# A change to a kernel

A Trainium2 kernel in raw Bass. Each change is traced through the code before it is run; then its result is given, and at the end why.

## The inputs

From the reference program:

~~~python
kernel_name = 'mk_vit_tower_d2_tok_img768_r4_1c9512'
~~~

The reference program's inputs, by name, type and shape:

~~~text
x: float32 [16, 3, 96, 96]
L0_tok_W_proj: float32 [192, 768]
L0_tok_b_proj: float32 [192]
L0_attn_gamma: float32 [192]
L0_attn_beta: float32 [192]
L0_attn_w_qkv: float32 [192, 2304]
L0_attn_w_out: float32 [768, 192]
L0_attn_b_out: float32 [192]
L0_ffn_w_in: float32 [1024, 192]
L0_ffn_g_in: float32 [192]
L0_ffn_w_out: float32 [192, 512]
L0_ffn_g_out: float32 [512]
L1_attn_qkv_weight: float32 [576, 192]
L1_attn_q_bias: float32 [192]
L1_attn_v_bias: float32 [192]
L1_attn_proj_weight: float32 [192, 192]
L1_attn_proj_bias: float32 [192]
L1_attn_ttt_lr_weight: float32 [12, 1, 192]
L1_attn_ttt_lr_bias: float32 [12, 1]
L1_attn_ttt_norm_weight: float32 [12, 16]
L1_attn_ttt_norm_bias: float32 [12, 16]
L1_attn_W1: float32 [12, 16, 16]
L1_attn_b1: float32 [12, 1, 16]
L1_ffn_gate_w: float32 [8, 192]
L1_ffn_w13: float32 [8, 1024, 192]
L1_ffn_w2: float32 [8, 192, 512]
L1_ffn_norm_w: float32 [8, 192]
~~~

## The kernel

This version passes the check below. Parts that the changes do not touch are left out, as marked.

~~~python
import math
from contextlib import ExitStack
import numpy as np
import concourse.bass as bass
from concourse import mybir
F32, F16, U32 = mybir.dt.float32, mybir.dt.float16, mybir.dt.uint32
ALU, ACT, AX = mybir.AluOpType, mybir.ActivationFunctionType, mybir.AxisListType
B, NP, D = 16, 36, 192
T = B * NP
CPP = 768
KC = CPP // 128
NT = -(-T // 128)
# ... lines 13 to 41 left out
ROWS = {}
# ... lines 43 to 45 left out
    ROWS[_name] = (_at, _n)
    _at += _n
NROW = _at
def rows_of(i):
    return min(128, T - 128 * i)
def tower(nc, d, out):
    ctx = ExitStack()
    with ctx:
        def sb(name, shape, dt=F32):
            return ctx.enter_context(nc.sbuf_tensor(name, shape, dt))
        def sem(name):
            return ctx.enter_context(nc.semaphore(name))
        bank = [ctx.enter_context(nc.psum_tensor(f"bank{i}", [128, 512], F32)) for i in range(8)]
# ... lines 59 to 123 left out
        def weight_parts(n, rows=HF):
# ... lines 125 to 160 left out
        xnT1 = sb("xnT", [HF + 1, 2, TT * TR])
        xnT = xnT1[0:HF, :, :]
        xnp1 = xnT1[:, :, :].rearrange("p j n -> p (j n)").bitcast(F16).rearrange("p (x j n) -> p x j n", x=2, j=2)
        xnp = xnp1[0:HF]
        rows = sb("rows", [128, NROW])
        def row(name, r=128):
            o, n = ROWS[name]
            return rows[0:r, o:o + n]
        cols = sb("cols", [HF, 10])
        nw = sb("nw", [128, 2, E])
        idf, idh = sb("idf", [128, 128]), sb("idh", [128, 128], F16)
# ... lines 172 to 181 left out
        wide = arena[:, KC * T:KC * T + 4 * FH]
# ... lines 183 to 190 left out
        wpj = sb("wpj", [HF, 2, D])
        gateT = sb("gateT", [HF, 2, E])
        st, mv = sb("st", [128, NT, 6]), sb("mv", [128, NT, 2])
# ... lines 194 to 201 left out
        bdw2 = row("b_proj", HF + 1).rearrange("p (j n) -> p j n", j=2)
        halves = row("vb", HF + 1).rearrange("p (h c) -> p h c", c=TD // 2)
        gam2, b1c = row("b_out", TR), row("b1", TR)
# ... lines 205 to 208 left out
        ones, nmagic, pmagic = sb("ones", [128, 1]), sb("nmagic", [128, 1]), sb("pmagic", [128, 1])
        kw = sb("kw", [128, NT])
        free = [sem(f"bank{i}_evacuated") for i in range(8)]
        full = [sem(f"bank{i}_filled") for i in range(8)]
        dve_s, act_s, pool_s = sem("dve_step"), sem("act_step"), sem("pool_step")
        ln_arg, ln_pow, ln_x = sem("ln_arg"), sem("ln_pow"), sem("ln_x")
        ld = {}
        def loaded(name):
            name = "tables" if name in TABLES else name
            if name not in ld:
                ld[name] = sem(f"loaded_{name}")
            return ld[name]
        zeroed = sem("zeroed")
# ... lines 222 to 227 stand in the diff
        w_scaled, w_rounded = sem("weight_scales"), sem("weights_rounded")
        bdw1_done = sem("bdw1_done")
        bdw2_done, bias_rows = sem("bdw2_done"), sem("bias_rows")
        expert_loaded = [sem(f"expert{e}_loaded") for e in range(E)]
        negated = sem("expert_hi_negated")
        x_hi, x_lo, wv_hi, wv_lo, wqk_negated, wo_negated = (sem(n) for n in (
            "patch_hi", "patch_lo", "wv_hi", "wv_lo", "wqk_high_negated", "wo_high_negated"))
        wk_lo, wq_lo, wo_lo = (sem(n) for n in ("wk_low_added", "wq_low_added", "wo_low_added"))
        xn_hi, xn_lo, q_hi, k_hi, v_hi, p_hi, p_lo, ao_hi = (sem(n) for n in (
            "xn_hi", "xn_lo", "q_hi", "k_hi", "v_hi", "p_hi", "p_lo", "ao_hi"))
        tt_sq, tt_var, tt_sqrt, tt_sig, tt_g = (sem(n) for n in (
            "ttt_square", "ttt_var", "ttt_sqrt", "ttt_sigmoid", "ttt_grad"))
        tw_hi, tw_lo, x1_hi = (sem(n) for n in ("ttt_weight_hi", "ttt_weight_lo", "ttt_x_hi"))
        z_squared, e_done, o_done = (sem(n) for n in ("ttt_z_squared", "ttt_rstd_spread", "ttt_out"))
        mk_done, lam, ex1, cw_done, xs_f, xs_hi, xs_done = (sem(n) for n in (
            "mask_done", "logit_gap", "gap_exp", "cw_done", "xs_scaled", "xs_hi", "xs_lo"))
        oh_done, oht_done, z_hi, act_hi, act_lo, yp_done = (sem(n) for n in (
            "onehot", "onehotT", "z_hi", "act_hi", "act_lo", "y_split"))
        cleared, placed, x_stored, picked, tok_done, tok_rows, sw_done, y_scaled = (sem(n) for n in (
            "scratch_cleared", "zero_made", "x_rows_stored", "choices_onehot", "tokens_marked", "token_rows",
            "slot_weights", "y_weighted"))
        summed = [sem(f"rows_added_to_sum{k}") for k in range(2)]
        sum_loaded = [sem(f"sum{k}_loaded") for k in range(2)]
        zr_loaded = [sem(f"rows_of_expert{e}_loaded") for e in range(E)]
        fin, stored = sem("output_ready"), sem("output_stored")
        use, count = {}, [0] * 8
        ring = [0, list(range(8))]
        def plan(*key, at=None):
# ... lines 256 to 258 left out
            use[key] = (at, count[at])
            count[at] += 1
        for i in range(NT):
            plan("embed", i)
        for i in range(NT):
            plan("xnT", i)
# ... lines 265 to 280 left out
        for n in range(2):
            for key in ("B", "Y", "A"):
                for t in range(3 * n, 3 * n + 3):
                    plan(key, t)
# ... lines 285 to 328 left out
        def at_bank(*key):
            return bank[use[key][0]]
        def claim(eng, *key):
            b, n = use[key]
            if n:
                eng.wait_ge(free[b], n)
            return bank[b]
        def wait_full(eng, *key):
            b, n = use[key]
            eng.wait_ge(full[b], n + 1)
            return bank[b]
        def wait_evac(eng, *key):
            b, n = use[key]
            eng.wait_ge(free[b], n + 1)
        def fills(ins, *key):
            ins.then_inc(full[use[key][0]], 1)
        def frees(ins, *key):
            ins.then_inc(free[use[key][0]], 1)
# ... lines 347 to 355 left out
            def then(self, ins):
                self.do(ins)
                self.settle()
        def expert_high(pool, e):
# ... lines 360 to 363 left out
            if e == E - 1:
                wait_full(pool, "proj", NT - 1)
            nc.gpsimd.dma_start(w13p[e][:, 0], d["w13"][:, e]).then_inc(expert_loaded[e], 16)
            nc.gpsimd.dma_start(w2p[e][:, 0], d["w2"][:, e]).then_inc(expert_loaded[e], 16)
        def negate_high(act, e):
            act.wait_ge(expert_loaded[e], 32)
            nc.scalar.activation(w13p[e][:, 1], w13p[e][:, 0], ACT.Copy, scale=-1.0).then_inc(negated, 1)
            nc.scalar.activation(w2p[e][:, 1], w2p[e][:, 0], ACT.Copy, scale=-1.0).then_inc(negated, 1)
# ... lines 372 to 374 left out
            nc.gpsimd.dma_start(w2p[e][:, 1], d["w2"][:, e], accum_op=ALU.add).then_inc(expert_loaded[e], 16)
        block = ctx.enter_context(nc.Block())
        @block.sync
        def _(sp):
            def load(dst, name, src=None):
                sp.dma_start(dst, d[name] if src is None else src).then_inc(loaded(name), 16)
            for k in range(KC):
                sp.dma_start(xraw[:, k, :], d["xT"][:, k, :]).then_inc(loaded(f"x{k}"), 16)
# ... lines 383 to 389 stand in the diff
            load(wqkvraw[:, :, WV_AT:], "wv", d["wqkv"][:, :, WV_AT:])
            sp.wait_ge(loaded("wk"), 16)
            sp.wait_ge(loaded("wq"), 16)
            load(rows[:, 0:o], "rows", d["rows"][0:o].partition_broadcast(128))
            load(rows[:, o + n:], "rows", d["rows"][o + n:].partition_broadcast(128))
            load(stage13, "w_in")
            load(stage2[:], "w_out2")
            for name, t in [("tri", tri), ("iota", iota), ("iota8", iota8), ("slot", slot),
                            ("tid", tid),
                            ("bmask", bmask), ("hsel", hsel), ("bd", bd), ("nw", nw), ("wvT", wb[0:HF, :, D:2 * D]),
                            ("wkn", wkn), ("w1s", w1s), ("wpj", wpj), ("gateT", gateT)]:
                load(t if name == "wvT" else t[:], name)
            load(wa[:], "wa")
            load(wb[0:HF, :, 2 * D:], "lrT")
            o, n = ROWS["lrb"]
            load(wb[HF:HF + 1, 0, 2 * D:], "lrT", d["rows"][o:o + n].partition_broadcast(1))
# ... lines 406 to 419 left out
            for k in range(2):
                sp.dma_start(y_sum[k].rearrange("(i p) d -> p i d", p=128),
                             zero[:, 0:D].unsqueeze(1).broadcast_to([128, NT + 1, D])).then_inc(cleared, 16)
# ... lines 423 to 435 left out
                sp.wait_ge(fin, i + 1)
                sp.dma_start(out[128 * i:128 * i + r, :], h[0:r, i, :]).then_inc(stored, 16)
            sp.wait_ge(stored, 16 * NT)
        @block.tensor
        def _(pe):
            mm, tr = nc.tensor.matmul, nc.tensor.transpose
            def warmed(n, bk=at_bank("xnT", 2)):
# ... lines 443 to 451 stand in the diff
                pe.wait_ge(x_lo, 2 * k + 2)
                for i in range(NT):
# ... lines 454 to 460 stand in the diff
            def x_transposed(key, ln, tiles=range(NT)):
                pe.wait_ge(loaded("idf"), 16)
                for i in tiles:
                    r = rows_of(i)
                    bk = claim(pe, key, i)
                    pe.wait_ge(ln_x, NT * ln + i + 1)
                    for j in range(2):
                        ins = tr(bk[0:HF, 128 * j:128 * j + r], xc[0:r, i, HF * j:HF * j + HF], idf[0:r, 0:r])
                    fills(ins, key, i)
            for i in range(NT):
                x_transposed("xnT", 0, (i,))
                if i < 2:
                    warmed(3)
                elif i != 3:
                    warmed(3 if i == 2 else 5, claim(pe, "v", 0, 0))
            pe.wait_ge(wv_lo, 1)
            for i in range(NT):
                r = rows_of(i)
                pe.wait_ge(xn_lo, i + 1)
                for c in range(2):
                    bk = claim(pe, "v", i, c)
                    for n, (a_, w_) in enumerate(PARTS):
                        for j in range(2):
                            ins = mm(bk[0:r, 0:384], x16[:, a_, j, 128 * i:128 * i + r],
                                     wqkv[:, w_, j, 1536 + 384 * c:1536 + 384 * c + 384], start=n + j == 0, stop=n == 2 and j == 1)
                    fills(ins, "v", i, c)
            def weight_sums():
                bk = claim(pe, "wmean")
                pe.wait_ge(wq_part, 2)
                pe.wait_ge(zeroed, 1)
                mm(bk[:, 0:1], ones[0:HF, :].broadcast_to([HF, 128]), wsum[0:HF, 0:1], start=True, stop=True)
                ins = mm(bk[:, 1:2], ones[:, :].broadcast_to([128, 128]), wsum[:, 1:2], start=True, stop=True)
                fills(ins, "wmean")
            def keys_queries(hp, n):
                for key, o, (c0, c1) in (("k", AH * AD, KCOLS[n]), ("q", 0, QCOLS[n])):
                    bk = claim(pe, key, hp, n)
                    pe.wait_ge(wk_lo if key == "k" else wq_lo, 16)
                    for m, (a_, w_) in enumerate(PARTS):
                        for j in range(2):
                            ins = mm(bk[:, 0:c1 - c0], wqkv[:, w_, j, o + 128 * hp:o + 128 * hp + 128],
                                     x16[:, a_, j, c0:c1], start=m + j == 0, stop=m == 2 and j == 1)
                    fills(ins, key, hp, n)
            def output_projection(i):
# ... lines 504 to 506 left out
                bk = claim(pe, "wo", i)
                for hp in range(HP):
                    for n, (a_, w_) in enumerate(PARTS):
                        ins = mm(bk[0:r, 0:D], aoT[:, a_, hp, 128 * i:128 * i + r], woT[:, w_, hp, :],
                                 start=hp + n == 0, stop=hp == HP - 1 and n == 2)
                fills(ins, "wo", i)
            def scores(p):
# ... lines 514 to 517 left out
                bk = claim(pe, "S", p)
# ... lines 519 to 542 left out
            def state_kernels(key, kernels, ready, n):
                bk = claim(pe, key)
                pe.wait_ge(ready, n)
                pe.wait_ge(loaded("wkn"), 16)
# ... lines 547 to 596 left out
            def keep_awake(n):
                for _ in range(n):
                    mm(bank[IDLE][:, :], idh[:, :], tri[:, 0:1].broadcast_to([128, 512]), start=True, stop=True)
            pe.wait_ge(free[IDLE], idle_from)
            pe.wait_ge(loaded("tri"), 16)
# ... lines 602 to 671 left out
            def ttt_linear(grp):
                for key, w, x, o, n in (("B", wb16, xnp1, 0, 2 * D), ("Y", wb16, xnp1, 2 * D, D + TH), ("A", wa16, xnp, D, D)):
                    for t in range(3 * grp, 3 * grp + 3):
# ... lines 675 to 679 left out
                        fills(ins, key, t)
            def state_queries(jo, n):
                bk = claim(pe, "Q", jo, n)
                for m, (a_, w_) in enumerate(PARTS):
                    for j in range(2):
                        ins = mm(bk[0:HF, 0:288], wa16[:, w_, j, HF * jo:HF * jo + HF], xnp[:, a_, j, 288 * n:288 * n + 288],
# ... lines 686 to 689 left out
            def weight_gradient(t):
                pe.wait_ge(tt_g, t // 3 + 1)
                wait_evac(pe, "A", t)
                for j in range(2):
                    bk = claim(pe, "gW", t, j)
                    for b in range(G3):
                        ins = mm(bk[0:HF + 1, HF * b:HF * b + HF], Km[:, G3 * t + b, j, :], GG[:, t, HF * j:HF * j + HF],
                                 start=True, stop=True)
                    fills(ins, "gW", t, j)
            def new_state(u):
# ... lines 700 to 706 left out
                bk = claim(pe, "Z", u)
                for j in range(2):
                    mm(bk[0:HF, TR * j:TR * j + TR], bdw1[:, j, :], q32[:, j, TR * u:TR * u + TR], start=True, stop=False)
                    images = min(G3, B - G3 * u)
                    for b in range(images):
                        c = TR * u + NP * b
                        ins = mm(bk[0:HF, TR * j + NP * b:TR * j + NP * b + NP], Wt[:, u % 2, j, HF * b:HF * b + HF],
                                 q32[:, j, c:c + NP], start=False, stop=b == images - 1)
                fills(ins, "Z", u)
            def state_norm(n):
                bk = claim(pe, "var", n)
                for t in range(3):
                    pe.wait_ge(z_squared, 3 * n + t + 1)
                    for j in range(2):
                        ins = mm(bk[0:TR, TH * t:TH * t + TH], sqf[:, t, j, :], hsel[:, j, :], start=j == 0, stop=j == 1)
                fills(ins, "var", n)
            state_queries(0, 0)
            pe.wait_ge(loaded("tables"), 16 * len(TABLES))
# ... lines 725 to 733 left out
            keep_awake(2)
            state_norm(0)
            for t in range(3, TT):
                weight_gradient(t)
            new_state(3)
            new_state(4)
            keep_awake(1)
# ... lines 741 to 748 stand in the diff
                    for t in range(3):
# ... lines 750 to 763 stand in the diff
                wait_evac(pe, "x2T", i)
                bk = at_bank("logits")
                for j in range(2):
                    ins = mm(bk[0:r, E * i:E * i + E], xnT[:, j, 128 * i:128 * i + r], gateT[:, j, :], start=j == 0, stop=j == 1)
                if i == NT - 1:
                    fills(ins, "logits")
            pe.wait_ge(loaded("gateT"), 16)
            claim(pe, "logits")
            for i in range(NT):
                x_transposed("x2T", 2, (i,))
                keep_awake(2)
# ... lines 775 to 777 left out
            keep_awake(10)
            bk = claim(pe, "pos")
            pe.wait_ge(mk_done, 1)
            pe.wait_ge(loaded("tables"), 16 * len(TABLES))
            for i in range(NT):
                r = rows_of(i)
                for k in range(i + 1):
                    ins = mm(bk[0:r, E * i:E * i + E], (tri if k == i else ones16)[0:rows_of(k), 0:r],
                             mk16[0:rows_of(k), k, :], start=k == 0, stop=k == i)
            fills(ins, "pos")
            keep_awake(15)
            def rows_transposed(e):
                pe.wait_ge(zr_loaded[e], 32)
                bk = claim(pe, "z", e)
                for j in range(2):
                    for k in range(2):
                        ins = tr(bk[:, CAP * j + SH * k:CAP * j + SH * k + SH],
                                 zr[:, e - 1, XW * k + 128 * j:XW * k + 128 * j + 128], idf[0:SH, 0:SH])
                fills(ins, "z", e)
            def rows_selected(e):
                pe.wait_ge(xs_hi, NT + 1)
                pe.wait_ge(oh_done, 1)
                bk = claim(pe, "z", e)
                for j in range(2):
                    for x in range(2):
                        if x == 1 and j == 0:
                            pe.wait_ge(xs_done, NT + 1)
                        for i in range(NT):
                            r = rows_of(i)
                            ins = mm(bk[:, CAP * j:CAP * j + CAP], xsp[0:r, x, i, 128 * j:128 * j + 128],
                                     oh[0:r, i, :], start=i == 0 and x == 0, stop=i == NT - 1 and x == 1)
                fills(ins, "z", e)
            def tokens_of_slots():
                pe.wait_ge(picked, 1)
                pe.wait_ge(tok_done, 1)
                bk = claim(pe, "tok")
                for s in range(2):
                    for x in range(2):
                        for i in range(NT):
                            r = rows_of(i)
                            ins = mm(bk[0:SH, E * s:E * s + E], ohc[0:r, x, i, SH * s:SH * s + SH], tok16[0:r, x, i, :],
                                     start=x == 0 and i == 0, stop=x == 1 and i == NT - 1)
                fills(ins, "tok")
            def slot_weights():
                pe.wait_ge(cw_done, 1)
                bk = claim(pe, "sw")
# ... lines 824 to 839 left out
            def up_gate(e):
                wait_evac(pe, "z", e)
                pe.wait_ge(expert_loaded[e], 64)
                for rnd in range(2):
                    for key, o in (("g", 0), ("u", FH)):
                        bk = claim(pe, key, e, rnd)
                        for m in range(2):
                            f = o + 128 * (2 * rnd + m)
                            w, z = w13p[e], zp2[e % 2]
                            for n, (wx, j, zx) in enumerate(((0, 0, 0), (0, 0, 1), (1, 0, 0),
                                                             (0, 1, 2), (1, 1, 2))):
                                ins = mm(bk[:, CAP * m:CAP * m + CAP], w[:, wx, j, f:f + 128], z[:, zx, :],
                                         start=n == 0, stop=n == 4)
                        fills(ins, key, e, rnd)
            def down(e):
                pe.wait_ge(act_lo, e + 1)
                bk = claim(pe, "y", e)
                for s in range(2):
                    n = 0
                    for m in range(4):
                        for wx, ax in ((0, 0), (0, 1), (1, 0)):
                            ins = mm(bk[0:SH, D * s:D * s + D], actp2[e % 2][:, ax, m, SH * s:SH * s + SH], w2p[e][:, wx, m, :],
# ... lines 862 to 864 left out
            def combine(e):
                pe.wait_ge(yp_done, LATE.index(e) + 1)
                pe.wait_ge(oht_done, LATE.index(e) + 1)
                for i in range(NT):
                    r = rows_of(i)
                    for s in range(2):
                        for x in range(2):
                            ins = mm(at_bank("acc", i // 2)[0:r, D * (i % 2):D * (i % 2) + D], ohT[:, LATE.index(e), s, 128 * i:128 * i + r],
# ... lines 873 to 878 left out
            keep_awake(6)
            for s in range(E + 1):
# ... lines 881 to 886 left out
                if s == 0:
                    slot_weights()
                    keep_awake(2)
                if 1 <= s < E:
                    down(s - 1)
            for b in range(3):
                bk = claim(pe, "acc", b)
                r, n = (128, 2 * D) if b < 2 else (T - 512, D)
                mm(bk[0:r, 0:n], tri[:, 0:1].broadcast_to([128, r]), tri[:, 0:1].broadcast_to([128, n]), start=True, stop=False)
            down(E - 1)
            for e in LATE:
                combine(e)
        @block.vector
# ... lines 900 to 908 stand in the diff
                v.tensor_scalar(arg[0:r, i:i + 1], mv[0:r, i, 1:2], A, c, ALU.mult, ALU.add).then_inc(ln_arg, 1)
            def normalise(n, i, last=True):
                r = rows_of(i)
                dve.wait_ge(ln_pow, n)
                ins = v.tensor_scalar(xc[0:r, i, :], h[0:r, i, :], mv[0:r, i, 0:1], rs[0:r, i:i + 1], ALU.subtract, ALU.mult)
                if last:
                    ins.then_inc(ln_x, 1)
                return ins
            for k in range(KC):
# ... lines 918 to 932 stand in the diff
            for i in range(NT):
                r = rows_of(i)
                dve.wait_ge(xn_hi, i + 1)
                v.tensor_tensor(x16[:, 1, :, 128 * i:128 * i + r], xnT[:, :, 128 * i:128 * i + r],
                                x16[:, 0, :, 128 * i:128 * i + r], ALU.subtract).then_inc(xn_lo, 1)
            for i in range(NT):
                r = rows_of(i)
                for c in range(2):
                    bk = wait_full(dve, "v", i, c)
                    dve.wait_ge(v_hi, 2 * i + c + 1)
                    frees(v.tensor_tensor(v_sb[0:r, i, 6 * c:6 * c + 6, :, 1], bk[0:r, 0:384].rearrange("p (h c) -> p h c", h=6),
                                          v_sb[0:r, i, 6 * c:6 * c + 6, :, 0], ALU.subtract), "v", i, c)
            def kq_low(hp, n):
# ... lines 946 to 952 left out
                frees(ins, "k", hp, n)
# ... lines 954 to 956 left out
                frees(v.scalar_tensor_tensor(out=qT[:, 1, hp, o], in0=bk[:, 0:o.stop - o.start], scalar=AD ** -0.5,
                                             in1=qT[:, 0, hp, o], op0=ALU.mult, op1=ALU.subtract), "q", hp, n)
            def state_sums():
                dve.wait_ge(loaded("rows"), 32)
                dve.wait_ge(loaded("w1s"), 16)
                dve.wait_ge(loaded("bd"), 16 * len(TABLES))
                st_.do(v.tensor_reduce(b1m[:], row("b1", TR).rearrange("p (a b) -> p a b", b=TD), AX.X, ALU.add))
# ... lines 964 to 966 left out
                st_.do(v.tensor_tensor(b1c[:].rearrange("p (a b) -> p a b", b=TD), row("b1", TR).rearrange("p (a b) -> p a b", b=TD),
                                       b1m[:].unsqueeze(2).broadcast_to([TR, TH, TD]), ALU.subtract))
                st_.then(v.tensor_tensor(w1s[:, :, :], w1s[:, :, :], wmean[:, :].unsqueeze(2).broadcast_to([HF, 2, TD]), ALU.subtract))
            def state_weights():
                for j in range(2):
                    v.tensor_tensor(bdw1[0:HF, j, :].rearrange("p (a b) -> p a b", b=TD),
                                    w1s[:, j, :].unsqueeze(1).broadcast_to([HF, HF // TD, TD]),
# ... lines 974 to 976 left out
            def residual(i):
                r = rows_of(i)
                bk = wait_full(dve, "wo", i)
                dve.wait_ge(hbias, 1)
                frees(v.tensor_tensor(h[0:r, i, :], bk[0:r, 0:D], h[0:r, i, :], ALU.add), "wo", i)
                wait_evac(dve, "wo", i)
                stats(i, 1.0 + 1e-6, 1e-11)
            def read_low(p):
# ... lines 985 to 987 left out
                frees(v.tensor_tensor(aoT[:, 1, :, o], bk[:, 0:432].rearrange("p (h q) -> p h q", h=HP), aoT[:, 0, :, o],
                                      ALU.subtract), "PV", p)
            def weight_means():
                bk = wait_full(dve, "wmean")
                st_.do(v.tensor_scalar(mw[:, 0:1], bk[:, 0:1], 1.0 / (2 * FH * D), 1e-5, ALU.mult, ALU.max))
                frees(v.tensor_scalar(mw[:, 1:2], bk[:, 1:2], 1.0 / (FH * D), 1e-5, ALU.mult, ALU.max), "wmean")
# ... lines 994 to 1189 left out
            def gradient(n, steps=()):
# ... lines 1191 to 1196 left out
                def spread(x):
                    return x.rearrange("p (t h) -> p t h", h=TH).unsqueeze(3).broadcast_to([TR, 3, TH, TD])
# ... lines 1199 to 1217 left out
            def state_variance(n):
                bk = wait_full(dve, "var", n)
                frees(v.tensor_scalar(heads(hv[0], n), bk[0:TR, 0:NH3], 1.0 / TD, 1e-6, ALU.mult, ALU.add), "var", n)
            def rstd_spread(n):
                head_rstd(n, 2 + n + 1)
                rb = heads(hv[1], n).rearrange("p (t h) -> p t h", h=TH).unsqueeze(3).broadcast_to([TR, 3, TH, TD])
                v.tensor_copy(E32[:, 3 * n:3 * n + 3, :].rearrange("p t (h c) -> p t h c", c=TD), rb).then_inc(e_done, 1)
            def output(n):
                g_ = slice(3 * n, 3 * n + 3)
                wait_evac(dve, "Z", 3 * n + 2)
                for j in range(2):
# ... lines 1229 to 1231 left out
                    frees(ins, "R", n, j)
                for j in range(2):
                    c = slice(3 * TR * n, 3 * TR * (n + 1))
                    wait_evac(dve, "R", n, j)
                    ins = v.scalar_tensor_tensor(out=xnT[:, j, c].rearrange("p (t n) -> p t n", t=3),
# ... lines 1237 to 1248 left out
            state_variance(0)
            w_step(3)
            w_step(4)
            rstd_spread(0)
            w_step(5)
            state_variance(1)
            rstd_spread(1)
# ... lines 1256 to 1270 stand in the diff
                v.tensor_scalar(xs[0:r, i, :], h[0:r, i, :], mv[0:r, i, 0:1], rs[0:r, NT + i:NT + i + 1],
                                ALU.subtract, ALU.mult).then_inc(xs_f, 1)
            bk = wait_full(dve, "logits")
            dve.wait_ge(zeroed, 5)
            st_.do(v.tensor_copy(lg[:, 0:NT - 1, :], bk[:, 0:E * (NT - 1)].rearrange("p (i e) -> p i e", e=E)))
            frees(v.tensor_copy(lg[0:64, NT - 1, :], bk[0:64, E * (NT - 1):E * NT]), "logits")
            st_.settle()
# ... lines 1278 to 1286 left out
            dve.wait_ge(loaded("tables"), 16 * len(TABLES))
            i8 = iota8[:, :].unsqueeze(1).broadcast_to([128, NT, E])
            st_.do(v.tensor_tensor(m1[:], i8, topf[:, :, 0:1].broadcast_to([128, NT, E]), ALU.is_equal))
            st_.do(v.tensor_tensor(m2[:], i8, topf[:, :, 1:2].broadcast_to([128, NT, E]), ALU.is_equal))
# ... lines 1291 to 1301 left out
            frees(v.tensor_scalar(posf[0:64, NT - 1, :], bk[0:64, E * (NT - 1):E * NT], 1.0, None, ALU.add), "pos")
# ... lines 1303 to 1307 left out
            dve.wait_ge(loaded("tables"), 16 * len(TABLES))
# ... lines 1309 to 1321 left out
            def z_low(e):
# ... lines 1323 to 1329 left out
                frees(ins, "z", e)
# ... lines 1331 to 1375 left out
            def token_index():
# ... lines 1377 to 1380 left out
                frees(v.scalar_tensor_tensor(out=sum_at[:], in0=at_, scalar=float(T), in1=empty[:], op0=ALU.add, op1=ALU.add), "tok")
            def y_weighed(e):
# ... lines 1383 to 1391 left out
                frees(ins, "y", e)
# ... lines 1393 to 1434 left out
                v.tensor_tensor(h[0:r, i, :], bk[0:r, D * (i % 2):D * (i % 2) + D], h[0:r, i, :], ALU.add).then_inc(fin, 1)
        @block.scalar
        def _(act):
            st_ = Steps(act, act_s)
            a = nc.scalar.activation
            def table(function):
                act.wait_ge(pool_s, 1)
# ... lines 1442 to 1447 stand in the diff
                a(wp16[:, 0, k, :], wpraw[:, k, :], ACT.Copy).then_inc(x_hi, 1)
# ... lines 1449 to 1454 stand in the diff
                    act.wait_ge(loaded("wk"), 16)
                    a(wqkv[:, 1, :, 768:1536], wqkv[:, 0, :, 768:1536], ACT.Copy, scale=-1.0).then_inc(wqk_negated, 1)
                bk = wait_full(act, "xnT", i)
                for j in range(2):
                    ins = a(xnT[:, j, 128 * i:128 * i + r], bk[0:HF, 128 * j:128 * j + r], ACT.Identity,
                            scale=cols[:, j:j + 1], bias=cols[:, 2 + j:3 + j])
                frees(ins, "xnT", i)
                wait_evac(act, "xnT", i)
                a(x16[:, 0, :, 128 * i:128 * i + r], xnT[:, :, 128 * i:128 * i + r], ACT.Copy).then_inc(xn_hi, 1)
            act.wait_ge(loaded("wq"), 16)
            a(wqkv[:, 1, :, 0:768], wqkv[:, 0, :, 0:768], ACT.Copy, scale=-1.0).then_inc(wqk_negated, 1)
            for i in range(NT):
                r = rows_of(i)
                for c in range(2):
                    bk = wait_full(act, "v", i, c)
                    a(v_sb[0:r, i, 6 * c:6 * c + 6, :, 0], bk[0:r, 0:384].rearrange("p (h c) -> p h c", h=6),
                      ACT.Copy).then_inc(v_hi, 1)
            def kq_high(hp, n):
                bk = wait_full(act, "k", hp, n)
                for x in range(2):
                    o = slice(64 * x, 64 * x + 64)
                    ins = a(Kbd[o, 0, hp, 8 * n:8 * n + 8, NP * x:NP * x + NP],
                            bk[o, 0:288].rearrange("p (b k) -> p b k", k=NP), ACT.Copy)
# ... lines 1478 to 1480 left out
                a(qT[:, 0, hp, c0:c1], bk[:, 0:c1 - c0], ACT.Copy, scale=AD ** -0.5).then_inc(q_hi, 1)
            def weight_summed(w, n):
                act.wait_ge(loaded("w_in"), 16)
                act.wait_ge(loaded("w_out2"), 16)
# ... lines 1485 to 1487 left out
            def read_high(p):
                bk = wait_full(act, "PV", p)
                a(aoT[:, 0, :, 72 * p:72 * p + 72], bk[:, 0:432].rearrange("p (h q) -> p h q", h=HP),
                  ACT.Copy).then_inc(ao_hi, 1)
            def softmax_high(p):
# ... lines 1493 to 1495 left out
                a(P16[:, p % 2, 0, :], P[:, p % 3, :], ACT.Copy).then_inc(p_hi, 1)
            def transposes_copied(p, c):
# ... lines 1498 to 1500 left out
                frees(a(PT[:, p % 2, c, :], bk[0:72, :].bitcast(F16)[:, 0:768], ACT.Copy), "PT", p, c)
# ... lines 1502 to 1509 left out
            act.wait_ge(loaded("woT"), 16)
            a(woT[:, 1], woT[:, 0], ACT.Copy, scale=-1.0).then_inc(wo_negated, 1)
# ... lines 1512 to 1545 left out
            act.wait_ge(loaded("wa"), 16)
            wait_full(act, "S", PAIRS - 1)
            a(wa16[:, 0], wa[:, :, :], ACT.Copy).then_inc(tw_hi, 1)
# ... lines 1549 to 1561 left out
            act.wait_ge(loaded("lrT"), 32)
# ... lines 1563 to 1565 left out
            a(wb16[:, 0, :, 2 * D + TH:], yw[:, :, :], ACT.Copy).then_inc(tw_hi, 1)
# ... lines 1567 to 1631 left out
            for i in range(NT):
                r = rows_of(i)
                bk = wait_full(act, "x1T", i)
                a(xnp[:, 0, :, 128 * i:128 * i + r], bk[0:HF, 0:256].rearrange("p (j n) -> p j n", j=2)[:, :, 0:r],
                  ACT.Copy).then_inc(x1_hi, 1)
            negate_high(act, 0)
            def k_masked(t):
                bk = wait_full(act, "A", t)
# ... lines 1640 to 1646 left out
            def copied(key, to, t):
                bk = wait_full(act, key, t)
                n = to.shape[2]
                frees(a(to[:, t, :], bk[0:TR, 0:n], ACT.Copy), key, t)
# ... lines 1651 to 1653 left out
            def q_biased(j, n):
                bk = wait_full(act, "Q", j, n)
                ins = a(q32[0:HF, j, 288 * n:288 * n + 288], bk[0:HF, 0:288], ACT.Identity, bias=cols[:, 8 + j:9 + j])
                frees(ins, "Q", j, n)
            def z_out(u):
# ... lines 1659 to 1663 left out
                frees(a(zT[:, u], z, ACT.Copy), "Z", u)
# ... lines 1665 to 1672 left out
            act.wait_ge(loaded("tables"), 16 * len(TABLES))
# ... lines 1674 to 1697 left out
                z_out(u)
            negate_high(act, 1)
            roots(2)
            negate_high(act, 2)
            for u in range(3, TT):
                z_out(u)
            roots(3)
# ... lines 1705 to 1718 stand in the diff
                a(xsp[0:r, 0, i, 0:D], xs[0:r, i, :], ACT.Copy).then_inc(xs_hi, 1)
            for r, c in ((128, slice(0, NT - 1)), (rows_of(NT - 1), slice(NT - 1, NT))):
                ins = a(xsp[0:r, 0, c, D:], xs[0:r, c, 128:], ACT.Copy)
            ins.then_inc(xs_hi, 1)
            act.wait_ge(lam, 1)
            a(wts[:, :, 1], wts[:, :, 0], ACT.Exp).then_inc(ex1, 1)
            table(ACT.Silu)
            negate_high(act, 6)
            def z_high(e):
# ... lines 1728 to 1730 left out
                st_.do(a(zp2[e % 2][:, 0, :], bk[:, 0:CAP], ACT.Copy, scale=nw[:, 0, e:e + 1]))
                a(zp2[e % 2][:, 2, :], bk[:, CAP:2 * CAP], ACT.Copy, scale=nw[:, 1, e:e + 1]).then_inc(z_hi, 1)
            def positions(e):
                if e > LATE[0]:
                    act.wait_ge(oht_done, LATE.index(e))
                for c in range(2):
                    bk = wait_full(act, "posb", e, c)
                    n = (384, T - 384)[c]
                    frees(a(posb[:, 384 * c:384 * c + n], bk[0:SH, 0:n], ACT.Copy), "posb", e, c)
            def gates(e):
                for rnd in range(2):
# ... lines 1742 to 1744 left out
                    frees(a(sgm[:, rnd, :], bk[:, 0:2 * CAP], ACT.Silu), "g", e, rnd)
            def activated_high(e):
# ... lines 1747 to 1750 left out
                a(actp2[e % 2][:, 0], actf[:, :, :], ACT.Copy).then_inc(act_hi, 1)
            def y_scaled_copy(e):
                act.wait_ge(sw_done, 1)
                bk = wait_full(act, "y", e)
                a(ys[:, e, 0:D], bk[0:SH, 0:D], ACT.Copy, scale=cws[:, 0, e:e + 1]).then_inc(y_scaled, 1)
                frees(a(ys[:, e, D:], bk[0:SH, D:2 * D], ACT.Copy, scale=cws[:, 1, e:e + 1]), "y", e)
            z_high(0)
            for s in range(E):
# ... lines 1759 to 1766 left out
                if s == 2:
                    negate_high(act, 7)
        @block.gpsimd
        def _(pool):
            st_ = Steps(pool, pool_s)
            g = nc.gpsimd
            g.memset(half_[:], -0.5).then_inc(pool_s, 1)
# ... lines 1774 to 1776 left out
            st_.do(g.memset(ones[:], 1.0))
# ... lines 1778 to 1786 left out
            pool.wait_ge(loaded(f"x{KC - 1}"), 32)
            for name, c in (("wk", AH * AD), ("wq", 0)):
                g.dma_start(wqkv[:, 0, :, c:c + AH * AD], d["wqkv"][:, :, c:c + AH * AD]).then_inc(loaded(name), 16)
# ... lines 1790 to 1803 left out
            wait_full(pool, "embed", NT - 1)
            g.memset(arenaV[0:72, :], 0.0).then_inc(zeroed, 1)
            g.dma_start(woT[:, 0], d["woT"]).then_inc(loaded("woT"), 16)
            pool.wait_ge(ln_x, NT)
            pool.wait_ge(loaded("rows"), 32)
# ... lines 1809 to 1813 left out
            ins.then_inc(hbias, 1)
            st_.settle()
            pool.wait_ge(hbias, 1)
            for name in ("wvT", "wa", "tables"):
                pool.wait_ge(loaded(name), 16 * len(TABLES) if name == "tables" else 16)
# ... lines 1819 to 1849 left out
            for p in range(PAIRS):
# ... lines 1851 to 1855 left out
                g.tensor_tensor(pv, pv, ri[:, p % 2, :].unsqueeze(2).broadcast_to([128, AH, NP]), ALU.mult).then_inc(normed, 1)
# ... lines 1857 to 1872 left out
            def y_weighed_by_norm(i):
                r = rows_of(i)
                wait_evac(pool, "up", i)
                g.tensor_tensor(sg[0:r, i % 4, :], y[0:r, i % 3, :], row("g_out", r), ALU.mult).then_inc(yg_done, 1)
# ... lines 1877 to 1892 left out
            ins.then_inc(hbias, 1)
            wait_full(pool, "down", NT - 1)
            pool.wait_ge(loaded("tables"), 16 * len(TABLES))
# ... lines 1896 to 1905 left out
            for i in range(NT):
# ... lines 1907 to 1910 left out
                if i == 1:
                    wait_full(pool, "proj", NT - 1)
# ... lines 1913 to 1944 left out
def laid_out(x):
# ... lines 1946 to 1951 left out
    rows = [x["L1_attn_v_bias"], x["L0_tok_b_proj"], x["L1_attn_ttt_lr_bias"].reshape(-1), x["L0_attn_b_out"], x["L0_ffn_g_in"],
# ... lines 1953 to 1972 left out
        "wpj": tiles(x["L1_attn_proj_weight"].T, HF),
# ... lines 1974 to 2000 left out
~~~

## The check

Each version is built for the chip and then run in the instruction-level simulator with its race detector on. The run must end, and the outputs must be finite and agree with the reference within bounds. A version can fail by a data race, a semaphore race, a deadlock, NaN or inf, wrong values, a read of memory that it has not written, or a refusal by the build. The simulator fills memory that was never written with NaN and refuses most reads of bytes that still belong to an earlier tile.

## Change 1, to the kernel above

~~~diff
--- before.py
+++ after.py
@@ -222,6 +222,7 @@
         v_stored, vbd_loaded = sem("v_stored"), [sem(f"v_of_pair{p}_loaded") for p in range(PAIRS)]
         exped, rinved, normed, hbias = sem("exped"), sem("rinved"), sem("normed"), sem("hbias")
         rows_made = sem("ttt_rows_made")
+        h_made = sem("h_copied")
         x_round, yg_done, sq_done, arg2, pow2, y_scale, c1_done, yi_done = (sem(n) for n in (
             "xi_rounded", "y_times_g", "ysq_done", "y_arg", "y_pow", "y_scale", "c1_done", "yi_quantised"))
         wq_part, wq_sum, wq_done = sem("weight_sums"), sem("weights_clipped"), sem("weights_quantised")
@@ -383,7 +384,6 @@
                 if k >= 2:
                     sp.dma_start(wpraw[:, k, :], d["wpT"][:, k, :]).then_inc(loaded(f"x{k}"), 16)
             o, n = ROWS["b_proj"]
-            load(rows[:, o:o + n], "row_proj", d["rows"][o:o + n].partition_broadcast(128))
             load(idf[:], "idf")
             load(cols[:], "cols")
             load(idh[:], "idh")
@@ -443,9 +443,12 @@
                 for _ in range(n):
                     mm(bk[:, :], ones16[:, :], ones16[:, 0:1].broadcast_to([128, 512]), start=True, stop=True)
             pe.wait_ge(pool_s, 2)
-            warmed(10)
-            for i in range(NT):
-                claim(pe, "embed", i)
+            warmed(8)
+            pe.wait_ge(loaded("row_proj"), 16)
+            pe.wait_ge(pool_s, 3)
+            for i in range(NT):
+                r = rows_of(i)
+                mm(claim(pe, "embed", i)[0:r, 0:D], ones[0:1, 0:1].broadcast_to([1, r]), row("b_proj", 1), start=True, stop=False)
             for k in range(KC):
                 if k == 1:
                     warmed(1)
@@ -454,7 +457,7 @@
                     r = rows_of(i)
                     for n, (a_, w_) in enumerate(PARTS):
                         ins = mm(at_bank("embed", i)[0:r, 0:D], xpT[:, a_, k, 128 * i:128 * i + r], wp16[:, w_, k, :],
-                                 start=k == 0 and n == 0, stop=k == KC - 1 and n == 2)
+                                 start=False, stop=k == KC - 1 and n == 2)
                     if k == KC - 1:
                         fills(ins, "embed", i)
             pe.wait_ge(loaded("idh"), 16)
@@ -741,8 +744,7 @@
             new_state(5)
             keep_awake(2)
             state_norm(1)
-            for n in range(2):
-                keep_awake(0 if n == 0 else 4)
+            def root_spread(n):
                 pe.wait_ge(e_done, n + 1)
                 for j in range(2):
                     bk = claim(pe, "R", n, j)
@@ -750,14 +752,25 @@
                         ins = mm(bk[0:HF, TR * t:TR * t + TR], E32[:, 3 * n + t, HF * j:HF * j + HF], idf[0:TR, 0:TR],
                                  start=True, stop=True)
                     fills(ins, "R", n, j)
+            def residual(i):
+                r = rows_of(i)
+                mm(claim(pe, "proj", i)[0:r, 0:D], idf[0:r, 0:r], h[0:r, i, :], start=True, stop=False)
+            root_spread(0)
+            pe.wait_ge(hbias, 2)
+            for i in range(3):
+                residual(i)
+            keep_awake(3)
+            root_spread(1)
+            for i in range(3, NT):
+                residual(i)
+            keep_awake(1)
             pe.wait_ge(loaded("wpj"), 16)
-            keep_awake(4)
             for i in range(NT):
                 r = rows_of(i)
                 pe.wait_ge(o_done, 1 if 128 * i + r <= 3 * TR else 2)
-                bk = claim(pe, "proj", i)
+                bk = at_bank("proj", i)
                 for j in range(2):
-                    ins = mm(bk[0:r, 0:D], xnT[:, j, 128 * i:128 * i + r], wpj[:, j, :], start=j == 0, stop=j == 1)
+                    ins = mm(bk[0:r, 0:D], xnT[:, j, 128 * i:128 * i + r], wpj[:, j, :], start=False, stop=j == 1)
                 fills(ins, "proj", i)
             def logits(i):
                 r = rows_of(i)
@@ -900,9 +913,14 @@
         def _(dve):
             st_ = Steps(dve, dve_s)
             v = nc.vector
-            def stats(i, A, c, second=None):
-                r = rows_of(i)
-                st_.then(v.bn_stats(st[0:r, i, :], h[0:r, i, :]))
+            def stats(i, A, c, second=None, key=None):
+                r = rows_of(i)
+                if key:
+                    bk = wait_full(dve, key, i)
+                    frees(v.bn_stats(st[0:r, i, :], bk[0:r, 0:D]), key, i)
+                    wait_evac(dve, key, i)
+                else:
+                    st_.then(v.bn_stats(st[0:r, i, :], h[0:r, i, :]))
                 st_.then(v.bn_aggr(mv[0:r, i, :], st[0:r, i, :]))
                 if second:
                     st_.do(v.tensor_scalar(arg[0:r, NT + i:NT + i + 1], mv[0:r, i, 1:2], *second, ALU.mult, ALU.add))
@@ -918,15 +936,12 @@
                 dve.wait_ge(x_hi, 2 * k + 2)
                 v.tensor_tensor(xpT[:, 1, k, :], xraw[:, k, :], xpT[:, 0, k, :], ALU.subtract).then_inc(x_lo, 1)
                 v.tensor_tensor(wp16[:, 1, k, :], wpraw[:, k, :], wp16[:, 0, k, :], ALU.subtract).then_inc(x_lo, 1)
-            dve.wait_ge(loaded("row_proj"), 16)
-            for i in range(NT):
-                r = rows_of(i)
-                bk = wait_full(dve, "embed", i)
-                frees(v.tensor_tensor(h[0:r, i, :], bk[0:r, 0:D], row("b_proj", r), ALU.add), "embed", i)
-                wait_evac(dve, "embed", i)
-                stats(i, 1.0 + 1e-5, 1e-10)
+            for i in range(NT):
+                stats(i, 1.0 + 1e-5, 1e-10, key="embed")
                 if i >= 1:
+                    dve.wait_ge(h_made, i)
                     normalise(i, i - 1)
+            dve.wait_ge(h_made, NT)
             normalise(NT, NT - 1)
             dve.wait_ge(wv_hi, 1)
             v.tensor_tensor(wqkv[:, 1, :, 1536:], wqkvraw[:, :, 1536:], wqkv[:, 0, :, 1536:], ALU.subtract).then_inc(wv_lo, 1)
@@ -1256,15 +1271,12 @@
             for n in range(2):
                 output(n)
             st_.settle()
-            dve.wait_ge(hbias, 2)
-            for i in range(NT):
-                r = rows_of(i)
-                bk = wait_full(dve, "proj", i)
-                frees(v.tensor_tensor(h[0:r, i, :], bk[0:r, 0:D], h[0:r, i, :], ALU.add), "proj", i)
-                wait_evac(dve, "proj", i)
-                stats(i, 1.0, 1e-5, (1.0 + 0.25e-6, 0.25e-11))
+            for i in range(NT):
+                stats(i, 1.0, 1e-5, (1.0 + 0.25e-6, 0.25e-11), key="proj")
                 if i >= 1:
+                    dve.wait_ge(h_made, NT + i)
                     normalise(3 * NT + i, i - 1)
+            dve.wait_ge(h_made, 2 * NT)
             normalise(4 * NT, NT - 1)
             for i in range(NT):
                 r = rows_of(i)
@@ -1442,6 +1454,8 @@
                 st_.then(a(warm[:, :], half_[:, 0:1], function, scale=-1.0))
             for k in range(2):
                 act.dma_start(wpraw[:, k, :], d["wpT"][:, k, :]).then_inc(loaded(f"x{k}"), 16)
+            o, n = ROWS["b_proj"]
+            act.dma_start(rows[0:1, o:o + n], d["rows"][o:o + n].unsqueeze(0)).then_inc(loaded("row_proj"), 16)
             for k in range(KC):
                 act.wait_ge(loaded(f"x{k}"), 32)
                 a(xpT[:, 0, k, :], xraw[:, k, :], ACT.Copy).then_inc(x_hi, 1)
@@ -1449,6 +1463,12 @@
             act.wait_ge(loaded("cols"), 16)
             act.wait_ge(loaded("wv"), 16)
             a(wqkv[:, 0, :, 1536:], wqkvraw[:, :, 1536:], ACT.Copy).then_inc(wv_hi, 1)
+            def h_copied(key, i):
+                r = rows_of(i)
+                wait_evac(act, key, i)
+                a(h[0:r, i, :], at_bank(key, i)[0:r, 0:D], ACT.Copy).then_inc(h_made, 1)
+            for i in range(NT):
+                h_copied("embed", i)
             for i in range(NT):
                 r = rows_of(i)
                 if i == 2:
@@ -1705,14 +1725,20 @@
             table(ACT.Exp)
             negate_high(act, 3)
             negate_high(act, 4)
-            negate_high(act, 5)
-            for i in range(NT):
+            def x2_evacuated(i):
                 r = rows_of(i)
                 bk = wait_full(act, "x2T", i)
                 if i == 0:
                     wait_full(act, "proj", NT - 1)
                 frees(a(xnT[:, :, 128 * i:128 * i + r], bk[0:HF, 0:256].rearrange("p (j n) -> p j n", j=2)[:, :, 0:r],
                         ACT.Copy), "x2T", i)
+            for i in range(NT):
+                h_copied("proj", i)
+                if i >= 1:
+                    x2_evacuated(i - 1)
+                if i == 2:
+                    negate_high(act, 5)
+            x2_evacuated(NT - 1)
             for i in range(NT):
                 r = rows_of(i)
                 act.wait_ge(xs_f, i + 1)
~~~

### Trace

1. Hunks in order.
- New semaphore `h_made`.
- Sync loses its 128-partition load of `b_proj`; `o, n` stay defined.
- PE embed: `warmed(8)`, waits on `row_proj` and `pool_s` 3, a K=1 fp32 bias matmul with start=True into each embed bank; the data matmuls become start=False.
- PE tail: `root_spread(n)`, `residual(i)` (idf times h into the proj bank, start=True), projections with start=False on `at_bank`.
- DVE `stats` gets `key`: bn_stats reads PSUM and frees the bank.
- Both DVE h additions vanish; `h_made` waits appear.
- ACT loads `rows[0:1, o:o+n]` by DMA.
- ACT `h_copied` after embed and proj; `x2_evacuated` interleaved; `negate_high(act, 5)` moved.

2. Embed values. T=576, NT=5, rows 128,128,128,128,64. Is the flag sequence right? Each bank gets one start=True over 0:r, columns 0:192. That clears the bank's bits in the written quadrants and sets those columns. Then k=0..5 add with start=False, stop at k=5, n=2. For i=4 quadrants 0 and 1 are covered by both writers. The Trainium skill's PSUM page states exactly this accumulate-where-set rule. The bias is ones(1,r) transposed times row(1,192), so every token row receives b_proj, equal to the removed add.

3. Operands of the bias matmul. `ones[0:1, 0:1].broadcast_to([1, r])` is a zero-step fp32 stationary, K=1; `row("b_proj", 1)` is [1,192]. Both start at partition 0 in SBUF: legal. Who writes them? The row comes from `act.dma_start(rows[0:1, o:o + n], ...)`, 16 on `row_proj`, and PE waits 16. No other DMA increments it; Sync's `rows` loads cover 0:o and o+n: only, so there is no overlap. ones comes from Pool's `st_.do(g.memset(ones[:], 1.0))`. half_ gives pool_s 1; PE already used 2 before touching ones16; 3 fits ones, but lines 1774-1776 are left out, so the exact number is not provable here.

4. Rows 1..127 of b_proj are now unloaded. Is there another reader? `bdw2 = row("b_proj", HF+1)` reuses 97 partitions. Its fills are in left-out lines. The printed addition that read r rows is removed, and no printed line reads the old bias from other partitions.

5. Embed evacuation. DVE: `frees(v.bn_stats(st..., bk[0:r, 0:D]), ...)`; ACT: `wait_evac(act, key, i)` then copies the bank. Two readers of one bank never run together, since ACT waits for the completion increment. bn_aggr waits for the same increment, so st is safe. bn_stats has one PSUM input, which VectorE may read.

6. But the free increment now fires before ACT has read. Can PE overwrite the bank? Assume the ring of eight from `ring = [0, list(range(8))]`: embed 0..4 in 0..4, xnT 0..4 in 5,6,7,0,1, v(0,0) in 2. xnT 3 writes bank 0 only after `ln_x` 4. That normalise follows h_made>=4, so copy 0 is complete. `warmed(3, claim(pe, "v", 0, 0))` at i=2 follows x_transposed(2), which needs ln_x 3 and hence h_made 3: bank 2 was copied. v(0,1) in bank 3 follows wv_lo, which DVE issues after h_made 5. The `warmed` default bank, xnT 2, is bank 7. All closed.

7. h reads. At i=1 DVE waits h_made 1, then normalises tile 0; i=4 waits 4 and normalises tile 3; the last waits 5. ACT alone increments h_made. Pool's bias work on h starts after `pool.wait_ge(ln_x, NT)`, hence after all copies. Cycle? ACT copy i needs stats i, which is issued before the DVE wait for h_made i. None.

8. Residual matmuls. PE waits hbias 2, the wait DVE used to make before reading h; PE then reads h, and idf was waited in x_transposed. fp32 times identity keeps h. start=True clears only the proj bank; later keep_awake writes go to bank[IDLE]. For proj 0..4, `start=False` for j=0,1 adds onto h. The sum matches the removed addition. ACT's later write of h follows proj full, then bn_stats, then evac: ordered after the PE read.

9. Claims out of former order: does residual(0..2) before root_spread(1) cycle? Assume seven rotating banks with IDLE aside: R(0,0),R(0,1),R(1,0),R(1,1) at r..r+3, proj 0..2 at r+4..r+6, proj 3,4 at r,r+1. Residuals 3,4 wait for R(0,0),R(0,1), freed in output(0), which needs no residual. Proj 0..2 would follow Z or var users, freed by z_out and state_variance. `rstd_spread(1)` precedes output(0) on DVE, so e_done 2 arrives. No cycle under that map; the 3/2 split fits it.

10. After proj. ACT order: h0, h1, x2evac0, h2, x2evac1, negate 5, h3, x2evac2, h4, x2evac3, x2evac4. DVE: stats0, stats1, h_made 6, normalise0, stats2, h_made 7, normalise1, stats3, h_made 8, normalise2. x2evac0 needs x2T 0, which needs ln_x 11, normalise0. x2evac1 needs normalise1, which needs h1. x2evac2 needs normalise2, needing h2. No cycle among these. `wait_full(act, "proj", NT - 1)` in x2evac0 keeps xnT from being overwritten before projection 4 has read it.

11. Bank reuse here. If x2T 2 takes proj 0's bank, it writes after ln_x 13, needing h_made 8: closed. Suspicion: `claim(pe, "logits")` waits only for free, before x2T 0. Were logits planned after x2T in seven banks, it would take proj 3's bank, and logits(0), gated by `wait_evac(pe, "x2T", 0)`, could write before ACT's h3. Were it proj 4's, stats4 would wait on h2, behind x2evac0, behind this claim: a cycle. Planned before x2T, matching the claim order, it takes r+2, R(1,0)'s bank, freed by output(1); then x2T 1..4 take proj 0..3, each behind ln_x 12..15 and h_made 7..10. The plan lines 285-328 are left out, so this is not decided by printed text.

12. `negate_high(act, 5)` later: its loads must be waited, `act.wait_ge(expert_loaded[e], 32)` does so. Its consumer adds the low part on Pool in left-out lines. If Pool waits for it inside its power loop after i=1, ACT reaches it needing only normalise1, so ln_pow for tile 1 suffices. The order of negated increments stays 3,4,5,6,7.

13. The moved DMA on ACT is a plain HWDGE copy. Semaphore names grow by one; the total cannot be formed here.

14. Weighing. No printed line gives a certain fault. The riskiest new access is ACT's read of a proj bank already marked free; for x2T it is closed by `dve.wait_ge(h_made, NT + i)` before normalise, with logits' placement as the open point, followed by pool_s 3. The claim order suggests logits is placed ahead of x2T. The forecast is that the version passes.

Verdict before the run: it passes the check (chance of passing: 66 in 100).

### Result

The version passed the check.

## Why change 1 passed

A near version failed with a data race:

~~~text
PsumBankConflict: PSUM bank conflict (core 0): Activation READ(bank0) and the earlier DVE READ(bank0) both use PSUM bank 0, partitions 0-31, and nothing orders them: the earlier instruction is DVE instruction #13 and engine Activation is only synchronized with DVE instructions through #12.
Prior Instruction I-2949 : DVE BNStats wait:S[bank0_filled]>=1 out=[dt.float32@st_set:[[30, 128], [1, 6]]] in=[dt.float32@bank0_set:[[512, 128], [1, 192]]]  update:S[bank0_evacuated]++1
[cut]
~~~

From that version to this one:

~~~diff
--- before.py
+++ after.py
@@ -1466,6 +1466,6 @@
             def h_copied(key, i):
                 r = rows_of(i)
-                bk = wait_full(act, key, i)
-                a(h[0:r, i, :], bk[0:r, 0:D], ACT.Copy).then_inc(h_made, 1)
+                wait_evac(act, key, i)
+                a(h[0:r, i, :], at_bank(key, i)[0:r, 0:D], ACT.Copy).then_inc(h_made, 1)
             for i in range(NT):
                 h_copied("embed", i)
~~~

The delicate spot is that DVE and ACT now both read each embed and proj bank. DVE does `frees(v.bn_stats(st[0:r, i, :], bk[0:r, 0:D]), key, i)`; ACT copies the same bank into h. `wait_evac(act, key, i)` orders them, because the increment it waits for sits on bn_stats itself.

The near version used `wait_full(act, key, i)`. That orders ACT only behind PE. PE had waited for `x_lo`, raised by two DVE subtractions for each of six k, so ACT was synchronized with DVE "through #12", while BNStats is #13. The message names both reads of bank 0, partitions 0-31. The rule comes from the message, and the Trainium skill's PSUM page agrees: reads against reads also collide.

The free count now rises before ACT reads, so reuse needs a second guard: `dve.wait_ge(h_made, i)`, `dve.wait_ge(h_made, NT + i)` and the two final waits stand before `normalise`, whose `ln_x` gates the transposes that reuse banks. With the ring in plain order, xnT 3 takes bank 0 behind `ln_x` 4, hence `h_made` 4. Dropping these waits is not run; the full bank map is in left-out lines.

On a chip. No chip run of this version is shown, and a pass in the simulator leaves that open.

The trace in hindsight. The forecast was right. Step 5 decided it: one bank, two readers, ordered by the evacuation count; the near run confirms that hazard. Recounted: `ln_x` 4 needs `h_made` 4; x2T 0 needs `ln_x` 11; x2T 1 to 4 need `ln_x` 12 to 15 and `h_made` 7 to 10. Steps 6, 9 and 11 rest on an assumed ring order; the message confirms only that one key checked here sits in bank 0. Step 3's `pool_s` 3 and step 12's Pool order rest on left-out lines. The pass settles, for the simulator, the doubts over `pool_s` 3, the logits placement and a cycle through `negate_high(act, 5)`.

To carry over. When a change gives a PSUM bank a second reading engine, check that the second reader waits for the first reader's completion rather than for the fill. If the bank's free count rises at the first read, find what holds the next writer until the second read is done.
